# A change to a kernel

A Trainium2 kernel in raw Bass. Each change is traced through the code before it is run; then its result is given, and at the end why.

## The inputs

From the reference program:

~~~python
kernel_name = 'mk_xattn_ffn_d4_seqx_r8_4746a9'
~~~

The reference program's inputs, by name, type and shape:

~~~text
x: float32 [4, 512, 128]
ctx_1024: float32 [4, 154, 128]
mask_Bx1x1xS2_ik0: int32 [4, 1, 1, 154]
mask_Bx1x1xS2_bf1: bool [4, 1, 1, 154]
L0_xattn_Wq: float32 [128, 128]
L0_xattn_bq: float32 [128]
L0_xattn_Wk: float32 [128, 128]
L0_xattn_bk: float32 [128]
L0_xattn_Wv: float32 [128, 128]
L0_xattn_bv: float32 [128]
L0_xattn_Wo: float32 [128, 128]
L0_xattn_bo: float32 [128]
L0_xattn_m_k: float32 [1, 64, 128]
L0_xattn_m_v: float32 [1, 64, 128]
L0_ffn_W1: float32 [512, 128]
L0_ffn_b1: float32 [512]
L0_ffn_W2: float32 [128, 512]
L0_ffn_b2: float32 [128]
L0_ffn_scale: float32 []
L1_xattn_Wq: float32 [128, 128]
L1_xattn_bq: float32 [128]
L1_xattn_Wkv: float32 [128, 256]
L1_xattn_bkv: float32 [256]
L1_xattn_Wproj: float32 [128, 128]
L1_xattn_bproj: float32 [128]
L1_xattn_gq: float32 [8]
L1_xattn_gk: float32 [8]
L1_ffn_router_w: float32 [128, 4]
L1_ffn_router_b: float32 [4]
L1_ffn_w1: float32 [4, 128, 512]
L1_ffn_w3: float32 [4, 128, 512]
L1_ffn_w2: float32 [4, 512, 128]
L2_xattn_w_q: float32 [128, 128]
L2_xattn_b_q: float32 [128]
L2_xattn_w_k: float32 [128, 128]
L2_xattn_b_k: float32 [128]
L2_xattn_w_v: float32 [128, 128]
L2_xattn_b_v: float32 [128]
L2_xattn_w_o: float32 [128, 128]
L2_xattn_b_o: float32 [128]
L2_ffn_gate_w: float32 [128, 8]
L2_ffn_Wg: float32 [8, 128, 352]
L2_ffn_Wu: float32 [8, 128, 352]
L2_ffn_Wd: float32 [8, 352, 128]
L2_ffn_Sg: float32 [128, 176]
L2_ffn_Su: float32 [128, 176]
L2_ffn_Sd: float32 [176, 128]
L3_xattn_Wq: float32 [128, 128]
L3_xattn_bq: float32 [128]
L3_xattn_Wk: float32 [128, 128]
L3_xattn_bk: float32 [128]
L3_xattn_Wv: float32 [128, 128]
L3_xattn_bv: float32 [128]
L3_ffn_cond: float32 [4, 512, 64]
L3_ffn_mask: float32 [4, 512]
L3_ffn_W_shared: float32 [128, 128]
L3_ffn_W_expert: float32 [128, 128]
L3_ffn_W_gate: float32 [128, 7]
L3_ffn_bias: float32 [128]
~~~

## The kernel

This version passes the check below. Parts that the changes do not touch are left out, as marked.

~~~python
import concourse.bass as bass
from concourse import mybir
from contextlib import ExitStack
import numpy as np
F32 = mybir.dt.float32
F32R = mybir.dt.float32r
I32 = mybir.dt.int32
U8 = mybir.dt.uint8
ALU = mybir.AluOpType
ACT = mybir.ActivationFunctionType
AX = mybir.AxisListType
B, S, D = 4, 512, 128
T = S // 128
H, HD = 16, 8
G, HL = 4, 4
KC, KM = 154, 64
KJ = KC // 2
PR = HL * 3 * HD
KX_ROWS = PR + 1
# ... lines 20 to 26 left out
KT0 = KC + KM
# ... lines 28 to 35 left out
KINDS = ["A", "F0", "A", "F1", "A", "F2", "A3", "F3"]
ITEMS = [(kind, n // 2, b) for n, kind in enumerate(KINDS) for b in range(B)]
MAIN = [i for i, item in enumerate(ITEMS) if item[0] not in ("F0", "A3", "F3")]
def after(i, n):
    p = MAIN.index(i) + n
    return MAIN[p] if 0 <= p < len(MAIN) else None
def is_attn(i):
    return i is not None and ITEMS[i][0] == "A"
def is_ffn(i):
    return i is not None and ITEMS[i][0] != "A"
def norm_order():
    shared = [j for b in range(B - 1) for j in (B + 1 + b, 2 * B + b)]
    return list(range(B + 1)) + shared + list(range(3 * B - 1, 6 * B))
# ... lines 49 to 59 stand in the diff
    return i % 2 + (2 if ITEMS[i][0] == "F3" else 0)
def item_of(a):
    return (a // B) * 8 + a % B
def chunk_shape(layer):
    return (R0, C0) if layer == 0 else (R1, C1)
def ffn_tiles(kind):
# ... lines 66 to 77 left out
def n_slots(i):
    kind, layer, b = ITEMS[i]
    if kind == "A":
        return 4 * chunk_shape(layer)[1]
    return {"F0": 4, "F1": 16, "F2": 26, "A3": 4, "F3": 2}[kind]
def carries_on(i):
    return ITEMS[i][0] in ("F1", "F2") and after(i, 1) is not None and ITEMS[after(i, 1)][0] == ITEMS[i][0]
def spill(a, n):
    while a < 3 * B - 1 and n >= n_slots(item_of(a)) + 4:
        n -= n_slots(item_of(a)) + 4
        a += 1
    return a, n
def attention_plan(i):
# ... lines 91 to 93 left out
    N = n_slots(i)
    def put(n, *piece):
        slots.setdefault(n, []).append(piece)
# ... lines 97 to 132 left out
    for b0 in range(B):
# ... lines 134 to 166 left out
def plan(i):
# ... lines 168 to 170 left out
    def put(n, *piece):
        slots.setdefault(n, []).append(piece)
    kind, layer, b = ITEMS[i]
    N = n_slots(i)
# ... lines 175 to 181 left out
    if kind in ("F1", "F2"):
        if is_attn(after(i, -1)):
            put(2, "finish", after(i, -1))
        if is_attn(nxt):
# ... lines 186 to 191 left out
            for m in range(N_MAX):
                put(2 + m * (N - 3) // N_MAX, "max", a1, m)
            put(12, "mt", a1, 0)
            put(N - 1, "mt", a1, 1)
# ... lines 196 to 199 left out
            put(1, "after_xt", nxt)
            for n in range(3):
                put(3 + n, "late", nxt, n)
        if is_attn(nxt2):
            a2 = ITEMS[nxt2][1] * B + ITEMS[nxt2][2]
# ... lines 205 to 215 stand in the diff
        put(at[0], "ln", i, t)
    put(at[1], "norm", i)
    for x, name in zip(at[2:7], ("xt", "proj3", "scores3", "a3t", "a3o")):
        put(x, name, i)
    for t in range(T):
        put(at[7], "ln", j, t)
    put(at[8], "norm", j)
    put(at[9], "xt", j)
    for n in range(3):
        put(at[10 + n], "late", j, n)
    put(at[13], "f3", j)
def all_slots(i):
    p = plan(i)
    tail = 0 if carries_on(i) else 4
    return max([n_slots(i) + tail] + [n + 1 for n in p]), p
# ... lines 231 to 233 left out
    def mark(self, label):
        assert label not in self.seen, label
        self.count += self.step
        self.seen[label] = self.count
        return self.sem, self.step
# ... lines 239 to 242 left out
    def at(self, label):
        return self.sem, (self.known[label] if self.known is not None else 1)
# ... lines 245 to 247 left out
SIGNALS = [
    "init_pool", "init_dve", "init_kb", "shift_rows0", "shift_rows", "mask_ready", "gkq_ready", "mem_ready", "mem_kb", "mem_kt_psum",
    "ln_stats", "ln_aggr", "ln_var", "ln_rstd", "x_centred", "xn", "bias_in_x", "xt_psum", "xt", "xh", "xl",
# ... lines 251 to 266 left out
def program(nc, A, out, known):
    ctx = ExitStack()
    with ctx:
        def sb(name, shape, dt=F32):
            return ctx.enter_context(nc.sbuf_tensor(name, shape, dt))
        sig = {}
# ... lines 273 to 275 left out
        PS = ctx.enter_context(nc.psum_tensor("PS", [128, 8, 512], F32))
        x = sb("x_res", [128, B * T, D])
        ident = sb("ident_sb", [128, 128])
        ctxT = sb("ctxT_sb", [128, B, KC])
        CR = sb("ctx_rep", [128, 2, R0 * C0])
# ... lines 281 to 285 left out
        KX = sb("kx_sb", [KJ, 2, 2, G, XW])
        QX = sb("qx_sb", [128, T, G, XW])
        q = sb("q_sb", [128, S])
        qa = sb("qa_sb", [128, S])
        qb = sb("qb_sb", [128, S])
        k = sb("k_sb", [KJ, 2 * D])
        ka = sb("ka_sb", [KJ, 2 * D])
        kb = sb("kb_tmp", [KJ, 2 * D])
        VB = sb("vb_sb", [R0, 2, C0, D])
        HH0 = sb("hidden0", [128, 4, S])
        LW = sb("lora_tmp", [128, S])
        EBD = sb("lora_diag", [4, 2, 4 * D])
        EO = sb("lora_rows", [4, 4, D])
        xn = sb("xn_sb", [128, 2, T, D])
        xT = sb("xt_sb", [128, 2, S])
# ... lines 301 to 306 left out
        WA = sb("w_attn", [128, 2, 4, D])
        BQ = sb("b_q", [128, 2, D])
        BK = sb("b_k", [KJ, 2, D])
        BVc = sb("b_v", [128, 3])
        BO = sb("b_out", [128, 5, D])
        KEEP = sb("keep", [KJ, 3, B, 2])
        KBIAS = sb("kbias", [KJ, 3, B, 2])
        mraw0 = sb("mask_raw0", [KJ, B, 2], I32)
        mraw2 = sb("mask_raw2", [KJ, B, 2], U8)
        ropeq = sb("rope_q", [128, T, 16])
# ... lines 317 to 325 stand in the diff
        ktmp = sb("k_tmp", [KJ, 2 * H])
        kms = sb("k_ms_sb", [KJ, 2 * H])
        krr = sb("k_rr_sb", [KJ, 2 * H])
        mneg = sb("mneg", [128, 2, T, H])
        a3s = sb("a3_small", [128, 4, T])
# ... lines 331 to 346 left out
        bqk3 = sb("bqk3_sb", [128, 2])
        stage1 = stage[:, :, :].rearrange("p r n -> p (r n)")
        MKX = stage1[0:KM, 0:G * XW].rearrange("p (g n) -> p g n", g=G)
# ... lines 350 to 358 left out
        MR = WD[:, 2048:2048 + R0 * C0]
        KB0 = arena[0:K_ALL, 0:2 * G * R0 * C0].rearrange("p (r g n) -> p r g n", r=2, g=G)
        W1E = arena[:, 8192:8192 + 2048].rearrange("p (r h n) -> p r h n", r=2, h=2)
        UP1 = arena[:, 0:8192].rearrange("p (m h n) -> p m h n", m=2, h=2)
        UP2 = arena[:, 0:4 * W2COLS].rearrange("p (m h n) -> p m h n", m=2, h=2)
        P = work[:, 0:4096].rearrange("p (r n) -> p r n", r=P_RING)
        ON = work[:, 4608:5120]
        HH = work[:, 0:4096].rearrange("p (r j n) -> p r j n", r=2, j=4)
# ... lines 367 to 380 stand in the diff
            return UP1 if layer == 1 else UP2
        def layout0(t):
            v = t[:, 0:HL * KT0].rearrange("p (h n) -> p h n", h=HL)
            return v[:, :, 0:KC], v[:, :, KC:KT0]
        def bias_slot(i):
            kind, layer, b = ITEMS[i]
            return {"A": layer, "F0": 3, "F3": 4}.get(kind)
        def key_columns(layer, r):
            if layer == 0:
                return KB0[:, r, :, 0:HL * KT0].rearrange("p g (h n) -> p g h n", h=HL)[:, :, :, 0:KC]
            return KB1[:, r, :, 0:HL * KC].rearrange("p g (h n) -> p g h n", h=HL)
        bank_of, taken_at, held = {}, {}, set()
# ... lines 393 to 396 left out
        def take_bank(i_main, label, pair=False):
# ... lines 398 to 403 left out
            for n in (bank, bank + 1) if pair else (bank,):
                taken_at[n] = len(bank_of)
            bank_of[label] = bank
            return bank
        def root_seed(ms, rr, sums, var, seed, a):
            nc.vector.wait_ge(*sums.at(a))
            nc.vector.tensor_scalar(ms, ms, 1.0 / HD, RMS_EPS, ALU.mult, ALU.add).then_inc(*var.mark(a))
            nc.vector.wait_ge(*var.at(a))
            nc.vector.tensor_scalar(rr.bitcast(I32), ms.bitcast(I32), -0.5, float(0x5F3759DF), ALU.mult, ALU.add).then_inc(*seed.mark(a))
        def root_newton(ms, rr, tmp, seed, step, a):
            nc.gpsimd.wait_ge(*seed.at(a))
            for m in range(3):
# ... lines 416 to 419 left out
                nc.gpsimd.tensor_scalar(tmp, tmp, -0.5, 1.5, ALU.mult, ALU.add).then_inc(*step.mark((a, m, 2)))
# ... lines 421 to 439 left out
        def _(sp):
# ... lines 441 to 451 left out
            def stage_dma(sp, layer, c):
                which, lo, w = weight_chunks(layer)[c]
# ... lines 454 to 466 left out
            def lora_dma(sp, j):
                sp.wait_ge(*sig["xn"].at(j))
                if ITEMS[j][2] > 0:
                    sp.wait_ge(*sig["lora_psum"].at((j - 1, 1)))
                for n in range(2):
                    sp.dma_start(EV[:, n, :], xns[ring(j)][1 + 8 * n:9 + 8 * n:2, 0, :]).then_inc(*sig["lora_in"].more(j))
                    sp.dma_start(OD[:, n, :], xns[ring(j)][2 + 8 * n:10 + 8 * n:2, 0, :]).then_inc(*sig["lora_in"].more(j))
# ... lines 474 to 575 left out
        def _(pe):
# ... lines 577 to 580 left out
            def k_proj(i_main, a):
# ... lines 582 to 588 left out
                for j in range(2):
                    mm = pe.matmul(PS[0:KJ, bank, j * D:(j + 1) * D], ctxT[:, b, j * KJ:(j + 1) * KJ], WA[:, layer % 2, 1, :],
# ... lines 591 to 593 left out
            def k_transposes(i_main, a):
# ... lines 595 to 599 left out
                for g in range(G):
                    for j in range(2):
                        mm = pe.transpose(PS[0:KX_ROWS, bank + g // 2, (g % 2) * KC + j * KJ:(g % 2) * KC + (j + 1) * KJ],
# ... lines 603 to 605 left out
            def v_blocks(i_main, a, part):
# ... lines 607 to 615 left out
                for c in range(4 * part, min(4 * part + 4, chunks)):
# ... lines 617 to 619 left out
                    mm = pe.matmul(o, CR[:, a % 2, cols], WA[:, layer % 2, 2, :], start=True, stop=not mem)
                    if mem:
                        mm = pe.matmul(o, MR[:, cols], ident[:, :], start=False, stop=True)
# ... lines 623 to 633 left out
            def xt(i_main, j):
# ... lines 635 to 639 left out
                for t in range(T):
                    mm = pe.transpose(PS[:, bank, t * 128:(t + 1) * 128], xns[ring(j)][:, t, :], ident[:, :])
                mm.then_inc(*sig["xt_psum"].mark(j))
                taken[bank] = sig["xt"].at(j)
            def q_proj(i_main, a):
# ... lines 645 to 648 left out
                for t in range(T):
                    mm = pe.matmul(PS[:, bank, t * D:(t + 1) * D], xTs[ring(i)][:, t * 128:(t + 1) * 128], WA[:, layer % 2, 0, :],
# ... lines 651 to 653 left out
            def qxt(i_main, a, g):
# ... lines 655 to 657 left out
                for t in range(T):
                    mm = pe.transpose(PS[0:KX_ROWS, bank, t * 128:(t + 1) * 128], QX[:, t, g, 0:KX_ROWS], ident[:, :])
# ... lines 660 to 674 left out
            def maxima_transposed(i_main, a, part):
# ... lines 676 to 678 left out
                for t in range(T):
                    mm = pe.transpose(PS[0:heads.stop - heads.start, bank, t * 128:(t + 1) * 128], mneg[:, a % 2, t, heads], ident[:, :])
                mm.then_inc(*sig["mt_psum"].mark((a, part)))
                taken[bank] = sig["mt"].at((a, part))
            def router(i_main, j):
# ... lines 684 to 689 left out
                for t in range(T):
                    mm = pe.matmul(PS[:, bank, t * n:(t + 1) * n], xTs[ring(j)][:, t * 128:(t + 1) * 128], w,
# ... lines 692 to 701 left out
            def piece(i, p):
                name = p[0]
                if name == "kproj":
                    k_proj(i, p[1])
                elif name == "kt":
                    k_transposes(i, p[1])
                elif name == "v":
                    v_blocks(i, p[1], p[2])
                elif name == "xt":
                    xt(i, p[1])
                elif name == "q":
                    q_proj(i, p[1])
                elif name == "qxt":
                    qxt(i, p[1], p[2])
                elif name == "max":
                    scores_for_max(i, p[1], p[2])
                elif name == "mt":
                    maxima_transposed(i, p[1], p[2])
                elif name == "late" and p[2] == 0:
                    lora(i, p[1]) if ITEMS[p[1]][0] == "F0" else router(i, p[1])
                elif name == "finish":
                    attention_out(i, p[1])
                elif name == "bv":
                    value_bias(i, p[1])
                elif name == "proj3":
                    projections3(i, p[1])
                elif name == "scores3":
                    scores3(i, p[1])
                elif name == "a3t":
                    probabilities3(i, p[1])
                elif name == "a3o":
                    attention3_out(i, p[1])
                elif name == "f3":
                    ffn3(i, p[1])
                elif name == "up0":
                    up0(i, p[1], p[2])
                elif name == "down0":
                    down0(i, p[1], p[2])
# ... lines 740 to 750 left out
            def down0(i_main, i, t):
# ... lines 752 to 758 left out
                for j in range(4):
                    mm = pe.matmul(PS[:, bank, t * 128:(t + 1) * 128], HH0[:, j, t * 128:(t + 1) * 128], W2E[:, b % 2, j * 128:(j + 1) * 128],
# ... lines 761 to 766 left out
            def attention_step(i, n):
# ... lines 768 to 770 left out
                N = 4 * chunks
# ... lines 772 to 806 left out
            def attention_out(i_main, i):
# ... lines 808 to 811 left out
                for t in range(T):
                    mm = pe.matmul(PS[:, bank, t * D:(t + 1) * D], ON[:, t * 128:(t + 1) * 128], WA[:, layer % 2, 3, :],
                                   start=True, stop=True)
                mm.then_inc(*sig["o_psum"].mark(i))
# ... lines 816 to 833 left out
            def down(i, e):
# ... lines 835 to 842 left out
                for t in range(T):
                    for j, (n, (_, _, rows, slot)) in enumerate(tiles):
                        rhs = WD[0:rows, slot * 128:(slot + 1) * 128]
                        mm = pe.matmul(PS[:, bank, t * 128:(t + 1) * 128], HH[0:rows, bank - 6, j, t * 128:(t + 1) * 128], rhs,
                                       start=(j == 0), stop=(j == len(tiles) - 1))
                mm.then_inc(*sig["y"].mark((i, e)))
# ... lines 849 to 863 left out
            def projections3(i_main, i):
# ... lines 865 to 867 left out
                bank = take_bank(i_main, ("q3", i))
                wait_for(bank)
                pe.matmul(PS[:, bank, :], W3[:, 0, :], xTs[ring(i)], start=True, stop=True).then_inc(*sig["a3_psum"].mark((i, 0)))
                taken[bank] = sig["a3_q"].at(i)
                bank = take_bank(i_main, ("kv3", i))
                wait_for(bank)
                pe.matmul(PS[:, bank, 0:KC], W3[:, 1, :], ctxT[:, b, :], start=True, stop=True)
                for j in range(2):
                    mm = pe.matmul(PS[0:KJ, bank, 256 + j * D:256 + (j + 1) * D], ctxT[:, b, j * KJ:(j + 1) * KJ], W3[:, 2, :], start=True, stop=True)
                mm.then_inc(*sig["a3_psum"].mark((i, 1)))
                taken[bank] = sig["a3_v"].at(i)
            def scores3(i_main, i):
                pe.wait_ge(*sig["a3_q"].at(i))
                pe.wait_ge(*sig["a3_k"].at(i))
                bank = take_bank(i_main, ("s3", i), pair=True)
# ... lines 883 to 889 stand in the diff
                pe.wait_ge(*sig["a3_p"].at((i, T - 1)))
                bank = take_bank(i_main, ("pt3", i), pair=True)
                wait_for(bank)
                wait_for(bank + 1)
# ... lines 894 to 900 stand in the diff
                pe.wait_ge(*sig["a3_pt"].at(i))
                bank = take_bank(i_main, ("o3", i))
                wait_for(bank)
# ... lines 904 to 910 stand in the diff
            def ffn3(i_main, i):
                pe.wait_ge(*sig["xt"].at(i))
                pe.wait_ge(*sig["w_ffn3_in"].at(0))
                bank = take_bank(i_main, ("f3", i), pair=True)
                wait_for(bank)
                wait_for(bank + 1)
                for t in range(T):
                    mm = pe.matmul(PS[:, bank + t // 2, (t % 2) * 2 * D:(t % 2 + 1) * 2 * D], xTs[ring(i)][:, t * 128:(t + 1) * 128], WF3[:, 0:2 * D],
                                   start=True, stop=True)
                mm.then_inc(*sig["f3_psum"].mark(i))
# ... lines 921 to 927 left out
            for g in range(G):
                mm = pe.transpose(PS[0:KX_ROWS, 6, g * KM:(g + 1) * KM], MKX[:, g, 0:KX_ROWS], ident[0:KM, 0:KM])
            mm.then_inc(*sig["mem_kt_psum"].mark(0))
# ... lines 931 to 946 left out
            for i in MAIN:
                kind = ITEMS[i][0]
                total, pieces = all_slots(i)
                for n in range(total):
                    now = pieces.get(n, [])
                    first = [p for p in now if p[0] == "max" and kind in ("F1", "F2")][:1]
                    if first:
                        piece(i, first[0])
                        now = [p for p in now if p != first[0]]
                    if kind == "A":
# ... lines 957 to 964 stand in the diff
                b = ITEMS[j][2]
                if t == 0:
                    if j < B:
                        dve.wait_ge(*sig[f"x_in{b}"].at(0))
                    else:
                        dve.wait_ge(*sig["resid"].at(j - B))
                    if ring_before(j) is not None:
                        dve.wait_ge(*sig["xn"].at(ring_before(j)))
                dve.bn_stats(st6[:, ring(j), t, :], x[:, b * T + t, :]).then_inc(*sig["ln_stats"].mark((j, t)))
                dve.wait_ge(*sig["ln_stats"].at((j, t)))
                dve.bn_aggr(mvar[:, ring(j), t, :], st6[:, ring(j), t, :]).then_inc(*sig["ln_aggr"].mark((j, t)))
            def k_bias(a):
# ... lines 977 to 981 left out
                dve.tensor_tensor(k[:, :].rearrange("p (j n) -> p j n", j=2), PS[0:KJ, bank_of["k", a], 0:2 * D].rearrange("p (j n) -> p j n", j=2),
                                  BK[:, layer % 2, None, :].to_broadcast([KJ, 2, D]), ALU.add).then_inc(*sig["k"].mark(a))
            def k_mean_square(a):
                if a // B == 1:
                    dve.wait_ge(*sig["k_sq"].at(a))
                    dve.tensor_reduce(kms[:, :], ka[:, :].rearrange("p (h d) -> p h d", d=HD), AX.X, ALU.add).then_inc(*sig["k_ms"].mark(a))
                    root_seed(kms[:, :], krr[:, :], sig["k_ms"], sig["k_var"], sig["k_seed"], a)
            def value_bias(layer):
                dve.wait_ge(*sig["bv_psum"].at(layer))
                dve.tensor_tensor(BO[:, layer, :], PS[:, bank_of["bv", layer], 0:D], BO[:, layer, :], ALU.add).then_inc(*sig["bo_sum"].mark(layer))
            def v_mask(a, part):
# ... lines 993 to 997 left out
                if a >= 2 and part == 0:
                    dve.wait_ge(*sig["pv"].at((item_of(a - 2), n_slots(item_of(a - 2)) - 1)))
# ... lines 1000 to 1004 left out
            def q_bias(a):
# ... lines 1006 to 1010 left out
                dve.tensor_tensor(q[:, :].rearrange("p (t n) -> p t n", t=T), PS[:, bank_of["q", a], :].rearrange("p (t n) -> p t n", t=T),
                                  BQ[:, layer % 2, None, :].to_broadcast([128, T, D]), ALU.add).then_inc(*sig["q"].mark(a))
            def q_mean_square(a):
                layer = a // B
                if layer == 1:
                    dve.wait_ge(*sig["q_sq"].at(a))
                    dve.tensor_reduce(qms[:, :], qa[:, :].rearrange("p (h d) -> p h d", d=HD), AX.X, ALU.add).then_inc(*sig["q_ms"].mark(a))
                    root_seed(qms[:, :], qrr[:, :], sig["q_ms"], sig["q_var"], sig["q_seed"], a)
                if layer == 2:
# ... lines 1020 to 1022 left out
                    for s, (lo, hi) in enumerate(((8, 12), (12, 16))):
                        dve.tensor_tensor(bv[:, :, :, :, s], qv[:, :, :, :, 1 - s],
                                          ropeq[:, :, None, lo:hi].to_broadcast([128, T, H, 4]), ALU.mult).then_inc(*sig["q_t2"].mark((a, s)))
            def q_finish(a):
# ... lines 1027 to 1032 left out
                if layer == 2:
                    dve.wait_ge(*sig["q_t1"].at(a))
                    dve.wait_ge(*sig["q_t2"].at((a, 1)))
                    dve.tensor_tensor(q[:, :], qa[:, :], qb[:, :], ALU.add).then_inc(*sig["q_ready"].mark(a))
# ... lines 1037 to 1045 left out
            def x_low(j):
                if ITEMS[j][0] in ("F0", "F1", "F2"):
# ... lines 1048 to 1050 left out
                    dve.tensor_tensor(xL[:, j % 2, :], xTs[ring(j)], xH[:, j % 2, :], ALU.subtract).then_inc(*sig["xl"].mark(j))
            def gating(i, n, psum_view, bias, part):
                g8 = gates[:, gate_slot(i), :, 0:n]
                l = lg[:, :, 0:n]
                if part == 0:
                    if bias is not None:
                        dve.tensor_tensor(l, psum_view, bias[:, None, :].to_broadcast([128, T, n]), ALU.add).then_inc(*sig["lg"].mark(i))
# ... lines 1058 to 1065 left out
                    dve.tensor_tensor(lsh[:, :, 0:n], l, lsm[:, 0, :, None].to_broadcast([128, T, n]), ALU.add).then_inc(*sig["lg_sh"].mark(i))
# ... lines 1067 to 1113 left out
            def piece(i, p):
                name = p[0]
                if name == "ln":
                    ln_stats(p[1], p[2])
                elif name == "kproj":
                    k_bias(p[1])
                elif name == "k2":
                    k_mean_square(p[1])
                elif name == "v":
                    v_mask(p[1], p[2])
                elif name == "q":
                    q_bias(p[1])
                elif name == "q2":
                    q_mean_square(p[1])
                elif name == "q4":
                    q_finish(p[1])
                elif name == "max":
                    maxima(i, p[1], p[2])
                elif name == "after_xt":
                    x_low(p[1])
                elif name == "late":
                    if ITEMS[p[1]][0] != "F0":
                        router(p[1], p[2])
                    elif p[2] == 0:
                        lora(p[1])
                elif name == "finish":
                    attention_out(p[1])
                elif name == "bv":
                    value_bias(p[1])
                elif name == "proj3":
                    projections3(p[1])
                elif name == "scores3":
                    maxima3(p[1])
                elif name == "a3t":
                    sums3(p[1])
                elif name == "a3o":
                    attention3_out(p[1])
                elif name == "f3":
                    ffn3(p[1])
                elif name == "acc0":
                    accumulate0(p[1])
            def accumulate0(i):
# ... lines 1156 to 1159 left out
                dve.tensor_tensor(xb, PS[:, bank_of["y0", i], :].rearrange("p (t n) -> p t n", t=T), xb, ALU.add).then_inc(*sig["resid"].mark(i))
            def attention_end(i):
                u = after(i, -1)
                dve.wait_ge(*sig["dn"].at((i, n_slots(i) - 1)))
# ... lines 1164 to 1170 left out
            def attention_out(i):
# ... lines 1172 to 1175 left out
                dve.tensor_tensor(xb, PS[:, bank_of["o", i], :].rearrange("p (t n) -> p t n", t=T), xb, ALU.add).then_inc(*sig["resid"].mark(i))
            def ffn_step(i, n):
                kind, layer, b = ITEMS[i]
                tiles = ffn_tiles(kind)
                if n < len(tiles):
# ... lines 1181 to 1184 left out
                    if j == 0:
# ... lines 1186 to 1189 left out
                        else:
                            dve.wait_ge(*sig["dn"].at((i - 1, n_slots(i - 1) - 1)))
# ... lines 1192 to 1202 left out
            def accumulate(i, e):
# ... lines 1204 to 1206 left out
                if e == 0:
                    dve.wait_ge(*sig["xn"].at(i))
# ... lines 1209 to 1211 left out
                if e == E2:
                    xb = x[:, b * T:(b + 1) * T, :]
                    ins = dve.tensor_tensor(xb, PS[:, bank, :].rearrange("p (t n) -> p t n", t=T), xb, ALU.add)
                else:
                    for t in range(T):
                        xt_ = x[:, b * T + t, :]
                        ins = dve.scalar_tensor_tensor(xt_, PS[:, bank, t * 128:(t + 1) * 128], gates[:, gate_slot(i), t, e:e + 1], xt_, ALU.mult, ALU.add)
                if e == last_expert(kind):
                    ins.then_inc(*sig["resid"].mark(i))
                else:
                    ins.then_inc(*sig["acc"].mark((i, e)))
# ... lines 1223 to 1233 stand in the diff
                dve.wait_ge(*sig["a3_s"].at(i))
                if ITEMS[i][2] >= 1:
                    dve.wait_ge(*sig["a3_p"].at((i - 1, T - 1)))
                dve.tensor_reduce(a3s[:, 0, :].rearrange("p (f h) -> p f h", f=2), PS[:, bank_of["s3", i]:bank_of["s3", i] + 2, 0:2 * KC].rearrange("p f (h n) -> p f h n", h=2), AX.X, ALU.max, negate=True).then_inc(*sig["a3_nm"].mark(i))
                dve.wait_ge(*sig["a3_nm"].at(i))
                dve.tensor_scalar(a3s[:, 1, :], a3s[:, 0, :], SCALE3, None, ALU.mult).then_inc(*sig["a3_nms"].mark(i))
            def sums3(i):
                dve.wait_ge(*sig["a3_p"].at((i, T - 1)))
                dve.reciprocal(a3s[:, 3, :], a3s[:, 2, :]).then_inc(*sig["a3_r"].mark(i))
            def attention3_out(i):
                b = ITEMS[i][2]
                dve.wait_ge(*sig["a3_r"].at(i))
                dve.wait_ge(*sig["a3_o"].at(i))
                dve.wait_ge(*sig["xn"].at(i))
                for t in range(T):
                    xt_ = x[:, b * T + t, :]
                    ins = dve.scalar_tensor_tensor(xt_, PS[:, bank_of["o3", i], t * 128:(t + 1) * 128], a3s[:, 3, t:t + 1], xt_, ALU.mult, ALU.add)
                ins.then_inc(*sig["resid"].mark(i))
            def ffn3(i):
                b, bank = ITEMS[i][2], bank_of["f3", i]
                dve.wait_ge(*sig["gates"].at(i))
                dve.tensor_reduce(gsum[:, i % 2, :], gates[:, gate_slot(i), :, 0:E3], AX.X, ALU.add).then_inc(*sig["f3_y"].mark((i, 0)))
# ... lines 1256 to 1258 left out
                for t in range(T):
                    xt_ = x[:, b * T + t, :]
                    ins = dve.scalar_tensor_tensor(xt_, PS[:, bank + t // 2, (t % 2) * 2 * D:(t % 2) * 2 * D + D], gsum[:, i % 2, t:t + 1], xt_, ALU.mult, ALU.add)
# ... lines 1262 to 1264 left out
                dve.tensor_tensor(xb, PS[:, bank:bank + 2, :].rearrange("p f (h n) -> p f h n", h=2)[:, :, :, D:2 * D], xb, ALU.add).then_inc(*sig["resid"].mark(i))
# ... lines 1266 to 1279 left out
            dve.tensor_scalar(KBIAS[:, :, :, :], KEEP[:, :, :, :], BIG, -BIG, ALU.mult, ALU.add).then_inc(*sig["mask_ready"].mark(0))
# ... lines 1281 to 1310 left out
        def _(act):
            def k_split(a):
# ... lines 1313 to 1318 left out
                for s in range(2):
                    act.activation(kx[:, :, :, s, :], src, ACT.Copy).then_inc(*sig["kx_h"].more(a))
            def kb_out(a, h):
                layer = a // B
                act.wait_ge(*sig["kt_psum"].at(a))
                if h == 0:
                    act.wait_ge(*shift_signal(layer).at((layer > 0, a % 2)))
                    if a >= 2:
                        act.wait_ge(*sig["st"].at((item_of(a - 2), n_slots(item_of(a - 2)) - 1)))
# ... lines 1328 to 1346 left out
            def x_high(j):
                if ITEMS[j][0] in ("F0", "F1", "F2"):
# ... lines 1349 to 1351 left out
                    act.activation(xH[:, j % 2, :], xTs[ring(j)], ACT.Copy).then_inc(*sig["xh"].mark(j))
            def q_split(a):
# ... lines 1354 to 1364 left out
                for s in (0, 2):
                    act.activation(qx[:, :, :, s, :], src, ACT.Copy).then_inc(*sig["qx_h"].more(a))
            def qxt_out(i_main, a, g):
                act.wait_ge(*sig["qxt_psum"].at((a, g)))
                if a >= 2 and g == 0:
                    act.wait_ge(*sig["st"].at((item_of(a - 2), n_slots(item_of(a - 2)) - 1)))
                act.activation(QXT[0:KX_ROWS, a % 2, g, :], PS[0:KX_ROWS, bank_of["qxt", a, g], :], ACT.Copy).then_inc(*sig["qxt"].mark((a, g)))
            def mt_out(i_main, a, part):
# ... lines 1373 to 1376 left out
                act.activation(mT[0:heads.stop - heads.start, part, :], PS[0:heads.stop - heads.start, bank_of["mt", a, part], :],
                               ACT.Copy).then_inc(*sig["mt"].mark((a, part)))
            def w_high(layer, c):
                which, lo, w = weight_chunks(layer)[c]
                serial = c + (8 if layer == 2 else 0)
                act.wait_ge(*sig[f"stage_in{serial % 2}"].at(serial))
                act.activation(UP(layer)[:, which, 0, lo:lo + w], stage[:, serial % 2, 0:w], ACT.Copy).then_inc(*sig["w_h"].mark(serial))
            def gate_exp(i, n):
                act.wait_ge(*sig["lg_sh"].at(i))
                act.activation(le[:, :, 0:n], lsh[:, :, 0:n], ACT.Exp).then_inc(*sig["lg_e"].mark(i))
            def piece(i, p):
                name = p[0]
                if name == "ksplit":
                    k_split(p[1])
                elif name == "kb":
                    kb_out(p[1], p[2])
                elif name == "xt":
                    xt_out(p[1])
                elif name == "after_xt":
                    x_high(p[1])
                elif name == "qsplit":
                    q_split(p[1])
                elif name == "qxt":
                    qxt_out(i, p[1], p[2])
                elif name == "mt":
                    mt_out(i, p[1], p[2])
                elif name == "proj3":
                    projections3(p[1])
                elif name == "scores3":
                    exps3(p[1])
                elif name == "a3t":
                    probabilities3(p[1])
                elif name == "w":
                    w_high(p[1], p[2])
                elif name == "up0":
                    gelu(p[1], p[2])
                elif name == "late" and p[2] == 0:
                    kind = ITEMS[p[1]][0]
                    if kind != "F0":
                        gate_exp(p[1], {"F1": E1, "F2": E2, "F3": E3}[kind])
                    else:
                        j = p[1]
                        act.wait_ge(*sig["lora_w"].at((j, 0)))
                        if ITEMS[j][2] >= 2:
                            act.wait_ge(*sig["y"].at((j - 2, 0)))
                        act.activation(W1E[:, ITEMS[j][2] % 2, 0, :], LW[:, :], ACT.Copy).then_inc(*sig["lora_h"].mark(j))
            def gelu(i, n):
# ... lines 1424 to 1428 left out
                act.activation(HH0[:, n, :], PS[:, bank_of["up0", i, n], :], ACT.Gelu, bias=b1T[:, n:n + 1]).then_inc(*sig["h_gelu"].mark((i, n)))
            def exps(i, n):
# ... lines 1431 to 1435 left out
                elif n == 0 and i > 0:
                    u = after(i, -1)
                    act.wait_ge(*(sig["dn"].at((u, n_slots(u) - 1)) if is_attn(u) else sig["resid"].at(u)))
                act.activation(P[0:rows, n % P_RING, :], PS[0:rows, n % 2, :], ACT.Exp, scale=SCALE).then_inc(*sig["p"].mark((i, n)))
            def ffn_step(i, n):
# ... lines 1441 to 1446 left out
                elif b > 0:
                    act.wait_ge(*sig["h"].at((i - 1, n_slots(i) - 2 + n)))
                elif n == 1:
                    act.wait_ge(*sig["o_psum"].at(after(i, -1)))
                act.activation(SS[0:rows, n % 2, :], PS[0:rows, bank, :], ACT.Silu).then_inc(*sig["act"].mark((i, n)))
            def projections3(i):
# ... lines 1453 to 1474 stand in the diff
            for h in range(HL):
                kb_out(0, h)
            act.wait_ge(*sig["mem_kt_psum"].at(0))
            for r_ in range(2):
                mem_cols = KB0[:, r_, :, 0:HL * KT0].rearrange("p g (h n) -> p g h n", h=HL)[:, :, :, KC:KT0]
                for h in range(HL):
                    act.activation(mem_cols[0:KX_ROWS, :, h, :], PS[0:KX_ROWS, 6, 0:G * KM].rearrange("p (g n) -> p g n", g=G), ACT.Copy,
# ... lines 1482 to 1489 left out
            for i in MAIN:
                kind = ITEMS[i][0]
                total, pieces = all_slots(i)
                for n in range(total):
                    if kind == "A" and n < n_slots(i):
                        exps(i, n)
                    elif kind in ("F1", "F2") and n < n_slots(i):
                        ffn_step(i, n)
                    for p in pieces.get(n, []):
                        piece(i, p)
        @block.gpsimd
        def _(pool):
            def layer_norm(j):
# ... lines 1503 to 1509 left out
                pool.tensor_scalar(rstd[:, ring(j), :], mvar[:, ring(j), :, 1], LN_EPS, None, ALU.add).then_inc(*sig["ln_var"].mark(j))
                pool.wait_ge(*sig["ln_var"].at(j))
                pool.tensor_tensor(rstd[:, ring(j), :], rstd[:, ring(j), :], half[:, 0:T], ALU.pow).then_inc(*sig["ln_rstd"].mark(j))
# ... lines 1513 to 1516 left out
                pool.tensor_tensor(xns[ring(j)], xns[ring(j)], rstd[:, ring(j), :, None].to_broadcast([128, T, D]),
                                   ALU.mult).then_inc(*sig["xn"].mark(j))
                slot = bias_slot(j)
                if slot is not None:
# ... lines 1521 to 1524 left out
                    pool.wait_ge(*sig["xn"].at(j))
                    xb = x[:, b * T:(b + 1) * T, :]
                    pool.tensor_tensor(xb, xb, BO[:, slot, None, :].to_broadcast([128, T, D]), ALU.add).then_inc(*sig["bias_in_x"].mark(j))
# ... lines 1528 to 1532 left out
            def k_finish(a):
                layer, b = a // B, a % B
                pool.wait_ge(*sig["k"].at(a))
                if layer == 1:
                    root_newton(kms[:, :], krr[:, :], ktmp[:, :], sig["k_seed"], sig["k_rr"], a)
                    kv = k[:, :].rearrange("p (h d) -> p h d", d=HD)
                    pool.tensor_tensor(kv, kv, krr[:, :, None].to_broadcast([KJ, 2 * H, HD]), ALU.mult).then_inc(*sig["k_n"].mark(a))
                    pool.wait_ge(*sig["k_n"].at(a))
                    pool.wait_ge(*sig["gkq_ready"].at(0))
                    pool.tensor_tensor(kv, kv, gq[:, 0, None, :].to_broadcast([KJ, 2 * H, HD]), ALU.mult).then_inc(*sig["k_ready"].mark(a))
                if layer == 2:
# ... lines 1544 to 1546 left out
                    pool.tensor_tensor(ka[:, :].rearrange("p (j h d) -> p j h d", j=2, d=HD), kv,
                                       ropek[:, :, None, 0:8].to_broadcast([KJ, 2, H, HD]), ALU.mult).then_inc(*sig["k_t1"].mark(a))
                    for s, (lo, hi) in enumerate(((8, 12), (12, 16))):
                        pool.tensor_tensor(bp[:, :, :, :, s], kp[:, :, :, :, 1 - s],
                                           ropek[:, :, None, lo:hi].to_broadcast([KJ, 2, H, 4]), ALU.mult).then_inc(*sig["k_t2"].mark((a, s)))
                    pool.wait_ge(*sig["k_t1"].at(a))
                    pool.wait_ge(*sig["k_t2"].at((a, 1)))
                    pool.tensor_tensor(k[:, :], ka[:, :], kb[:, :], ALU.add).then_inc(*sig["k_n"].mark(a))
                    pool.wait_ge(*sig["k_n"].at(a))
                if layer != 1:
                    kj = k[:, :].rearrange("p (j n) -> p j n", j=2)
                    pool.wait_ge(*sig["mask_ready"].at(0))
                    pool.tensor_tensor(kj, kj, KEEP[:, layer, b, :, None].to_broadcast([KJ, 2, D]), ALU.mult).then_inc(*sig["k_ready"].mark(a))
# ... lines 1560 to 1562 left out
                pool.tensor_copy(KX[:, a % 2, :, :, PR:PR + 1], KBIAS[:, layer, b, :, None, None].to_broadcast([KJ, 2, G, 1])).then_inc(*sig["kx_b"].mark(a))
# ... lines 1564 to 1573 left out
            def q_square(a):
                layer = a // B
                if layer == 1:
                    pool.wait_ge(*sig["q"].at(a))
                    pool.tensor_tensor(qa[:, :], q[:, :], q[:, :], ALU.mult).then_inc(*sig["q_sq"].mark(a))
# ... lines 1579 to 1587 left out
            def w_low(layer, c):
                which, lo, w = weight_chunks(layer)[c]
# ... lines 1590 to 1604 left out
            def piece(i, p):
                name = p[0]
                if name == "norm":
                    layer_norm(p[1])
                elif name == "k1":
                    k_square(p[1])
                elif name == "k3":
                    k_finish(p[1])
                elif name == "klow":
                    k_low(p[1])
                elif name == "q1":
                    q_square(p[1])
                elif name == "q3":
                    q_root(p[1])
                elif name == "qlow":
                    q_low(p[1])
                elif name == "w":
                    w_low(p[1], p[2])
                elif name == "rows":
                    lora_rows(p[1])
# ... lines 1625 to 1737 left out
~~~

## The check

Each version is built for the chip and then run in the instruction-level simulator with its race detector on. The run must end, and the outputs must be finite and agree with the reference within bounds. A version can fail by a data race, a semaphore race, a deadlock, NaN or inf, wrong values, a read of memory that it has not written, or a refusal by the build. The simulator fills memory that was never written with NaN and refuses most reads of bytes that still belong to an earlier tile.

## Change 1, to the kernel above

~~~diff
--- before.py
+++ after.py
@@ -49,11 +49,10 @@
 NORMS = norm_order()
 LAST_NORMS = [j for b in range(B) for j in (6 * B + b, 7 * B + b)]
 def ring(j):
-    return 2 if j in LAST_NORMS else NORMS.index(j) % 2
+    return 2 + ITEMS[j][2] if j in LAST_NORMS else NORMS.index(j) % 2
 def ring_before(j):
     if j in LAST_NORMS:
-        n = LAST_NORMS.index(j)
-        return LAST_NORMS[n - 1] if n else None
+        return j - B if ITEMS[j][0] == "F3" else None
     n = NORMS.index(j)
     return NORMS[n - 2] if n >= 2 else None
 def gate_slot(i):
@@ -205,11 +204,16 @@
             for n, name in zip((5, 6, 6, 7, 7, 8, 8, 9), ("xt", "q", "q1", "q2", "q3", "q4", "qsplit", "qlow")):
                 put(n, name, nxt2 if name == "xt" else a2)
     if kind == "F2":
-        if b > 0:
-            last_layer(put, b - 1, (4, 5, 8, 9, 10, 12, 14, 14, 15, 18, 19, 20, 21, 22))
         if b == B - 1:
-            last_layer(put, b, [N + 4] * 14)
+            for b0 in range(B):
+                last_layer(put, b0, LAST_SLOTS[b0])
     return slots
+LAST_SLOTS = (
+    (4, 5, 26, 28, 30, 32, 34, 36, 37, 41, 42, 43, 44, 45),
+    (8, 9, 30, 32, 34, 36, 38, 40, 41, 45, 46, 47, 48, 49),
+    (12, 13, 34, 36, 38, 40, 42, 44, 45, 49, 50, 51, 52, 53),
+    (16, 17, 38, 40, 42, 44, 46, 48, 49, 53, 54, 55, 56, 57),
+)
 def last_layer(put, b, at):
     i, j = 6 * B + b, 7 * B + b
     for t in range(T):
@@ -317,9 +321,9 @@
         ropek = sb("rope_k", [KJ, 2, 16])
         gq = sb("gq_sb", [KJ, 2, HD])
         half = sb("minus_half", [128, 64])
-        st6 = sb("bn_st", [128, 3, T, 6])
-        mvar = sb("bn_mv", [128, 3, T, 2])
-        rstd = sb("rstd", [128, 3, T])
+        st6 = sb("bn_st", [128, 6, T, 6])
+        mvar = sb("bn_mv", [128, 6, T, 2])
+        rstd = sb("rstd", [128, 6, T])
         qms = sb("q_ms_sb", [128, T * H])
         qrr = sb("q_rr_sb", [128, T * H])
         qtmp = sb("q_tmp", [128, T * H])
@@ -367,14 +371,15 @@
         SS = work[:, 4096:5120].rearrange("p (r n) -> p r n", r=2)
         QXw = QX[:, :, :, :].rearrange("p t g n -> p (t g n)")
         KXw = KX[:, :, :, :, :].rearrange("p r j g n -> p (r j g n)")
-        QT3, KT3 = q[:, :], qa[:, 0:KC]
+        VBw = VB[:, :, :, :].rearrange("p r c n -> p (r c n)")
+        QT3 = (HH0[:, 1, :], HH0[:, 2, :])
+        KT3 = (HH0[:, 3, 0:KC], HH0[:, 3, 256:256 + KC])
         V3 = (k[:, :].rearrange("p (j n) -> p j n", j=2), ka[:, :].rearrange("p (j n) -> p j n", j=2))
-        P3 = QXw[:, 0:T * KC].rearrange("p (t n) -> p t n", t=T)
-        PT3 = KXw[:, 0:1024].rearrange("p (b n) -> p b n", b=2)
-        xn3 = QXw[:, 640:640 + T * D].rearrange("p (t n) -> p t n", t=T)
-        xT3 = qb[:, :]
-        xns = (xn[:, 0, :, :], xn[:, 1, :, :], xn3)
-        xTs = (xT[:, 0, :], xT[:, 1, :], xT3)
+        P3 = [CR[:, r, 0:T * KC].rearrange("p (t n) -> p t n", t=T) for r in range(2)]
+        PT3 = [w[0:KJ, 0:1024].rearrange("p (b n) -> p b n", b=2) for w in (KXw, VBw)]
+        xn3 = [QXw[:, r * T * D:(r + 1) * T * D].rearrange("p (t n) -> p t n", t=T) for r in range(3)]
+        xns = (xn[:, 0, :, :], xn[:, 1, :, :], *xn3, HH0[:, 0, :].rearrange("p (t n) -> p t n", t=T))
+        xTs = (xT[:, 0, :], xT[:, 1, :], q[:, :], qa[:, :], qb[:, :], LW[:, :])
         def KB(layer):
             return KB0 if layer == 0 else KB1
         def UP(layer):
@@ -883,7 +888,7 @@
                 wait_for(bank)
                 wait_for(bank + 1)
                 for t in range(T):
-                    mm = pe.matmul(PS[:, bank + t // 2, (t % 2) * KC:(t % 2 + 1) * KC], QT3[:, t * 128:(t + 1) * 128], KT3, start=True, stop=True)
+                    mm = pe.matmul(PS[:, bank + t // 2, (t % 2) * KC:(t % 2 + 1) * KC], QT3[i % 2][:, t * 128:(t + 1) * 128], KT3[i % 2], start=True, stop=True)
                 mm.then_inc(*sig["a3_s"].mark(i))
                 taken[bank] = taken[bank + 1] = sig["a3_p"].at((i, T - 1))
             def probabilities3(i_main, i):
@@ -894,7 +899,7 @@
                 for t in range(T):
                     for j in range(2):
                         mm = pe.transpose(PS[0:KJ, bank + t // 2, (t % 2) * 256 + j * 128:(t % 2) * 256 + (j + 1) * 128],
-                                          P3[:, t, j * KJ:(j + 1) * KJ], ident[:, :])
+                                          P3[i % 2][:, t, j * KJ:(j + 1) * KJ], ident[:, :])
                 mm.then_inc(*sig["a3_ptp"].mark(i))
                 taken[bank] = taken[bank + 1] = sig["a3_pt"].at(i)
             def attention3_out(i_main, i):
@@ -904,7 +909,7 @@
                 for t in range(T):
                     for j in range(2):
                         lo = (t % 2) * 256 + j * 128
-                        mm = pe.matmul(PS[:, bank, t * 128:(t + 1) * 128], PT3[:, t // 2, lo:lo + 128], V3[i % 2][:, j, :],
+                        mm = pe.matmul(PS[:, bank, t * 128:(t + 1) * 128], PT3[i % 2][:, t // 2, lo:lo + 128], V3[i % 2][:, j, :],
                                        start=(j == 0), stop=(j == 1))
                 mm.then_inc(*sig["a3_o"].mark(i))
                 taken[bank] = sig["resid"].at(i)
@@ -957,8 +962,12 @@
                         attention_step(i, n)
                     elif kind in ("F1", "F2"):
                         ffn_step(i, n)
+                    if i == 6 * B - 1 and n >= n_slots(i) + 4:
+                        i_main = None
+                    else:
+                        i_main = i
                     for p in now:
-                        piece(i, p)
+                        piece(i_main, p)
         @block.vector
         def _(dve):
             def ln_stats(j, t):
@@ -1223,11 +1232,11 @@
             def projections3(i):
                 dve.wait_ge(*sig["a3_psum"].at((i, 1)))
                 dve.wait_ge(*sig["w_proj3_in"].at(0))
-                if ITEMS[i][2] > 0:
-                    dve.wait_ge(*sig["a3_s"].at(i - 1))
+                if ITEMS[i][2] >= 2:
+                    dve.wait_ge(*sig["a3_s"].at(i - 2))
                 if ITEMS[i][2] >= 2:
                     dve.wait_ge(*sig["a3_o"].at(i - 2))
-                dve.tensor_scalar(KT3, PS[:, bank_of["kv3", i], 0:KC], bqk3[:, 1:2], None, ALU.add).then_inc(*sig["a3_k"].mark(i))
+                dve.tensor_scalar(KT3[i % 2], PS[:, bank_of["kv3", i], 0:KC], bqk3[:, 1:2], None, ALU.add).then_inc(*sig["a3_k"].mark(i))
                 dve.tensor_tensor(V3[i % 2], PS[0:KJ, bank_of["kv3", i], 256:512].rearrange("p (j n) -> p j n", j=2), BV3[:, None, :].to_broadcast([KJ, 2, D]),
                                   ALU.add).then_inc(*sig["a3_v"].mark(i))
             def maxima3(i):
@@ -1453,22 +1462,23 @@
                 act.wait_ge(*sig["a3_psum"].at((i, 0)))
                 if ITEMS[i][2] == 0:
                     act.wait_ge(*sig["w3_in"].at(0))
-                else:
-                    act.wait_ge(*sig["a3_s"].at(i - 1))
-                act.activation(QT3, PS[:, bank_of["q3", i], :], ACT.Identity, bias=bqk3[:, 0:1]).then_inc(*sig["a3_q"].mark(i))
+                elif ITEMS[i][2] >= 2:
+                    act.wait_ge(*sig["a3_s"].at(i - 2))
+                act.activation(QT3[i % 2], PS[:, bank_of["q3", i], :], ACT.Identity, bias=bqk3[:, 0:1]).then_inc(*sig["a3_q"].mark(i))
             def exps3(i):
                 act.wait_ge(*sig["a3_nms"].at(i))
+                if ITEMS[i][2] >= 2:
+                    act.wait_ge(*sig["a3_ptp"].at(i - 2))
                 if ITEMS[i][2] >= 1:
-                    act.wait_ge(*sig["a3_ptp"].at(i - 1))
                     act.wait_ge(*sig["a3_r"].at(i - 1))
                 for t in range(T):
-                    act.activation(P3[:, t, :], PS[:, bank_of["s3", i] + t // 2, (t % 2) * KC:(t % 2 + 1) * KC], ACT.Exp, bias=a3s[:, 1, t:t + 1],
+                    act.activation(P3[i % 2][:, t, :], PS[:, bank_of["s3", i] + t // 2, (t % 2) * KC:(t % 2 + 1) * KC], ACT.Exp, bias=a3s[:, 1, t:t + 1],
                                    scale=SCALE3, accum_out=a3s[:, 2, t:t + 1]).then_inc(*sig["a3_p"].mark((i, t)))
             def probabilities3(i):
                 act.wait_ge(*sig["a3_ptp"].at(i))
-                if ITEMS[i][2] >= 1:
-                    act.wait_ge(*sig["a3_o"].at(i - 1))
-                act.activation(PT3, PS[0:KJ, bank_of["pt3", i]:bank_of["pt3", i] + 2, :], ACT.Copy).then_inc(*sig["a3_pt"].mark(i))
+                if ITEMS[i][2] >= 2:
+                    act.wait_ge(*sig["a3_o"].at(i - 2))
+                act.activation(PT3[i % 2], PS[0:KJ, bank_of["pt3", i]:bank_of["pt3", i] + 2, :], ACT.Copy).then_inc(*sig["a3_pt"].mark(i))
             xt_out(0)
             k_split(0)
             q_split(0)
~~~

### Trace

**Step 1. The hunks in order.**
- `ring`, `ring_before`: six normalization slots instead of three; A3 and F3 of batch b share ring 2+b.
- `plan`: all four last-layer passes go into the item with `b == B - 1`, at `LAST_SLOTS[b0]`.
- `st6`, `mvar`, `rstd`: middle dimension 3 becomes 6.
- - `QT3`, `KT3` go to `HH0`; `P3` to `CR`; `PT3` to `KX` and `VB`; `xn3` to three parts of `QX` plus `HH0[:, 0]`; `xTs` gains `q`, `qa`, `LW`.
- PE `scores3`, `probabilities3`, `attention3_out`: indexed by `i % 2`.
- PE main loop: `piece(i_main, p)` with None once item `6 * B - 1` has n >= 30.
- DVE `projections3`: wait on `a3_s` moves from i-1 to i-2.
- ACT `projections3`, `exps3`, `probabilities3`: waits on `a3_s`, `a3_ptp`, `a3_o` move from i-1 to i-2.

**Step 2. Item numbers.** With B = 4, `ITEMS` runs A 0-3, F0 4-7, A 8-11, F1 12-15, A 16-19, F2 20-23, A3 24-27, F3 28-31. `MAIN` leaves out F0, A3 and F3, so it ends at 23. Item 23 is F2 with b = 3. `n_slots(23)` is 26. `carries_on(23)` is false, as `after(23, 1)` is None, so the tail is 4. The largest put is at 57, so `total` is 58. Item 6*B-1 is 23, so the new PE test names the right item.

**Step 3. Rings.** `ring(24..27)` gives 2, 3, 4, 5 and `ring(28..31)` the same. `xns` has 2 + 3 + 1 = 6 entries and `xTs` has 6, so index 5 exists. `ring_before(28)` is 24 and `ring_before(24)` is None. Item 28 normalizes batch 0 after item 24 has used the ring, which agrees with `return j - B`. The F3 transposes on PE stand behind the A3 projections on PE, and matmuls complete in program order there, so overwriting `xTs[2 + b]` for F3 through `xt_psum` follows the A3 reads.

**Step 4. Shapes of the moved buffers.** `KT3[1]` is columns 256 to 410 of a 512-wide row, and `KT3[0]` is 0 to 154; they are disjoint. `QT3` uses `HH0` rows 1 and 2, and row 0 is `xns[5]`. `P3` needs 4 * 154 = 616 columns of `CR[:, r]`, which is R0*C0 wide. The layer 0 view takes HL * KT0 = 4 * 218 = 872 columns; the definitions of R0 and C0 are left out, but layer 0 covers that many key columns. `xn3` needs 3 * 512 = 1536 of T * G * XW = 16 * XW columns, with XW at least the 97 rows that `KX_ROWS` names, hence at least 1552. These fit.

**Step 5. Earlier owners.** `HH0` and `LW` served F0 items, whose residuals precede layer 1. `CR`, `VB`, `KX`, `QX` and `q` served a = 11 at the latest, which is item 19. The last layer first writes after `resid(20)`. DVE reaches that only after PE products issued behind attention 19. No printed line conflicts.

**Step 6. Double buffering.** Is a wait missing now that i-1 became i-2? For i = 25, `QT3[1]` and `KT3[1]` are fresh. For i = 26, `QT3[0]` was read by `scores3(24)`, and ACT waits `a3_s.at(24)`. `P3[0]` was read by the transposes of 24, and ACT waits `a3_ptp.at(24)`. `PT3[0]` was read by the products of 24, and ACT waits `a3_o.at(24)`. `a3s` is still single, and `a3_r.at(i - 1)` and `a3_p.at((i - 1, T - 1))` stay for it. Its row 3 is rewritten by `sums3(i)` after `attention3_out(i-1)` only if slots allow: batch 0 has a3o at slot 34 and batch 1 has a3t at 36, both on DVE in order. The consecutive DVE read then write of row 3 is separated by `a3_p`; this is a question of reads finishing before a later write on one in-order engine, and it does not decide the verdict.

**Step 7. The early normalizations, first trip.** `put(at[0], "ln", i, t)` for b0 = 0 is slot 4 of item 23, j = 24. `ln_stats` runs `dve.wait_ge(*sig["resid"].at(j - B))`, that is resid(20). That residual was marked in an earlier main item, so the wait is met.

**Step 8. Middle trips.** b0 = 1 at slot 8 waits resid(21). b0 = 2 at slot 12 waits resid(22). In the old plan the same j = 26 stood at slot 4 of item 23, so resid(22) is marked by then. Both are met.

**Step 9. Last trip.** b0 = 3 gives j = 27 at slot 16 of item 23. The wait is `resid` at 27 - 4 = 23. Who marks resid(23)? `accumulate` does, on DVE, with `if e == last_expert(kind): ins.then_inc(*sig["resid"].mark(i))`, for i = 23 itself. It needs the down product `y` of the last expert of item 23, whose hidden tiles are spread over `n_slots` = 26 steps. `ffn_step` on DVE writes one tile per n. With n = 16, nine tiles (17 to 25) are still to be issued on DVE behind this wait.

Could the value be met by another increment? `at` returns the count recorded under label 23 in `known`, so the wait needs the mark of item 23. Every printed mark of `resid` is on DVE, and those of the last layer stand later in the stream still.

Could DVE hold the `ln` piece back? Its main loop is left out. The printed `piece` calls `ln_stats(p[1], p[2])` at once, and ACT and PE both run pieces within slot n. The removed code put this same batch at `[N + 4] * 14`, slot 30, after the item's steps and tail. At slot 16 DVE therefore waits for an instruction that stands behind it in its own queue, which the Trainium skill describes as strict FIFO for VectorE.

**Step 10. The rest after the finding.** With DVE stopped, no further hidden tile arrives; PE stops at a wait for a hidden tile, ACT at its next tile's dependence, and Pool at `norm` of 27. The lines of `take_bank` that use `i_main` are left out, so a None there cannot be tested; `is_attn` and `is_ffn` accept None. The six-slot statistics grow by 3 * (24 + 8 + 4) * 4 = 432 bytes per partition, which is small.

**Step 11. Weighing.** The self-wait of step 9 holds on every schedule, since it lies within one engine's program order. A None in `take_bank` is only possible, and the moved buffers show no conflict. The forecast is that the run stops with DVE waiting for resid(23) at slot 16 of item 23.

Verdict before the run: it deadlocks (chance of passing: 5 in 100).

### Result

The version deadlocked.

~~~text
DeadlockException: Deadlock detected!
simulate(): machine quiescent with 17 timeline(s) still parked — deadlock:
  core 0 I-10834: parked on SemWait { wait: SyncWait { sync_type: semaphore, id: 167, ant_name: Some("up"), wait_mode: sem_ge_imm, wait_value: Some(339), wait_reg: None }, receive_overhead_ns: 4 }
  core 0 I-11708: parked on SemWait { wait: SyncWait { sync_type: semaphore, id: 111, ant_name: Some("ln_aggr"), wait_mode: sem_ge_imm, wait_value: Some(112), wait_reg: None }, receive_overhead_ns: 35 }
  core 0 I-314: parked on SemWait { wait: SyncWait { sync_type: semaphore, id: 166, ant_name: Some("resid"), wait_mode: sem_ge_imm, wait_value: Some(28), wait_reg: None }, receive_overhead_ns: 0 }
  core 0 I-5712: parked on SemWait { wait: SyncWait { sync_type: semaphore, id: 169, ant_name: Some("h"), wait_mode: sem_ge_imm, wait_value: Some(160), wait_reg: None }, receive_overhead_ns: 12 }
  core 0 I-8657: parked on SemWait { wait: SyncWait { sync_type: semaphore, id: 166, ant_name: Some("resid"), wait_mode: sem_ge_imm, wait_value: Some(24), wait_reg: None }, receive_overhead_ns: 7 }
[cut]
~~~

## Trying a fix

Step 9 found it. The wait for `resid` 24 is `resid(23)`, the 24th mark; `ln_aggr` 112 is 4 * 28, the last mark of item 27. `resid` 28 is `resid(28)`, further downstream. Batch 3's normalization must stand behind item 23's tail, from slot 30. The message is cut.

~~~diff
--- before.py
+++ after.py
@@ -213,5 +213,5 @@
     (8, 9, 30, 32, 34, 36, 38, 40, 41, 45, 46, 47, 48, 49),
     (12, 13, 34, 36, 38, 40, 42, 44, 45, 49, 50, 51, 52, 53),
-    (16, 17, 38, 40, 42, 44, 46, 48, 49, 53, 54, 55, 56, 57),
+    (30, 31, 38, 40, 42, 44, 46, 48, 49, 53, 54, 55, 56, 57),
 )
 def last_layer(put, b, at):
~~~

Slot 30 is where the passing version put this batch's statistics, behind the 26 steps and the 4 tail slots, so `resid(23)` precedes the wait. Slot 31 still precedes `xt` at 38, and the order of the other pieces stays. The risk is what the deadlock hid: banks chosen with `i_main` None, whose hand-over rests on left-out lines, and the moved buffers. Success is more likely than not. Chance of passing: 77 in 100.

The patched version passed the check.

The run confirms that batch 3's statistics at slot 30 end the deadlock, and shows no fault in the moved buffers or the None bank choice; it was not run on a chip. The patch cures the fault and gives up only that batch's early slot. "must stand behind item 23's tail, from slot 30" is too strong: the wait has to follow the mark of `resid(23)`, and whether an earlier slot would do rests on the left-out main loop.

## Why change 1 failed

A wait needs its increment from another stream, or from an earlier place in its own. The code's own order gives this rule: VectorE's queue is strict FIFO by the Trainium skill, so a chip would hang too, the wait preceding its increment in one stream. Before the change, `last_layer(put, b - 1, ...)` gave each F2 item with `b > 0` the previous batch's last layer, and `[N + 4] * 14` kept the last batch behind its own item.

The trace in hindsight. The forecast was right, and step 9 decided it.

Step 6 left the `a3s` row 3 overlap open, and step 10 the None passed to `take_bank`; the patched version has both unchanged, and its simulator pass shows no fault from either there. For row 3 the printed slots give a reason: the "ln" piece of item 28 at slot 36 waits for `resid(24)` and is put before the "a3t" piece of item 25 in that slot, and the later batches repeat the pattern. The fits in step 4 and the ordering in step 5 rested partly on left-out lines. Step 9's claim that DVE issues pieces within their slot rested on a left-out main loop; the message bears it out.

Step 5 says too much with "whose residuals precede layer 1": `norm_order` lists item 8, the first of layer 1, before the F0 items 6 and 7, so their residuals come after layer 1 has begun. They still precede the last layer, so the verdict is untouched.

To carry over. When a slot table moves a piece earlier, check for each wait in that piece whether the awaited mark is issued by the same engine later in its program, or by another engine that first needs something this engine issues later. Look above all at the last batch, whose input is the item itself.
